# A change to a kernel

A Trainium2 kernel in raw Bass. Each change is traced through the code before it is run; then its result is given, and at the end why.

## The inputs

The reference program's inputs, by name, type and shape:

~~~text
L0_attn_hidden_states: float32 [8, 256, 256]
L0_attn_Wq: float32 [2048, 256]
L0_attn_Wk: float32 [8192, 256]
L0_attn_Wv: float32 [8192, 256]
L0_attn_conv_q: float32 [2048, 4]
L0_attn_conv_k: float32 [8192, 4]
L0_attn_conv_v: float32 [8192, 4]
L0_attn_Wf1: float32 [128, 256]
L0_attn_Wf2: float32 [2048, 128]
L0_attn_Wb: float32 [64, 256]
L0_attn_A_log: float32 [16]
L0_attn_dt_bias: float32 [2048]
L0_attn_Wg1: float32 [128, 256]
L0_attn_bg1: float32 [128]
L0_attn_Wg2: float32 [2048, 128]
L0_attn_bg2: float32 [2048]
L0_attn_onorm_w: float32 [128]
L0_attn_Wo: float32 [256, 2048]
L0_ffn_SU_ug: float32 [256]
L0_ffn_SU_dp: float32 [1024]
L0_ffn_Wscale_ug: float32 [2048]
L0_ffn_Wscale_dp: float32 [256]
L0_ffn_W_up: float32 [1024, 256]
L0_ffn_W_gate: float32 [1024, 256]
L0_ffn_W_down: float32 [256, 1024]
~~~

## The kernel

This version passes the check below. Parts that the changes do not touch are left out, as marked.

~~~python
from contextlib import ExitStack
import numpy as np
import concourse.bass as bass
from concourse import mybir
F32 = mybir.dt.float32
U32 = mybir.dt.uint32
ALU = mybir.AluOpType
ACT = mybir.ActivationFunctionType
P = 128
T = 256
D = 256
R = 4
INTER = 1024
SCALE = 128.0 ** -0.5
LN_SHIFT = 20
NBLK = 9
MUL, ADD, SUB, MAX = ALU.mult, ALU.add, ALU.subtract, ALU.max
C_ID, C_ONE, C_MEAN, C_RESET, C_BD, C_MD = 0, 128, 256, 384, 896, 928
# ... lines 19 to 22 left out
def constants():
# ... lines 24 to 33 left out
    ts, m = r % 8, (r % 32) // 8
# ... lines 35 to 48 left out
class Queue:
    def __init__(self, sem, serial=False):
        self.sem, self.n, self.items, self.last, self.seen = sem, 0, [], None, {}
        self.serial = serial
    def do(self, f):
        if self.serial and self.last is not None:
            self.wait(self.tok())
        self.last = [f, None]
        self.items.append(self.last)
    def tok(self):
        if self.last[1] is None:
            self.n += 1
            self.last[1] = (self.sem, 1, self.n)
        return self.last[1][0], self.last[1][2]
    def wait(self, *toks):
        for t in toks:
            if t is not None and self.seen.get(t[0].name, 0) < t[1]:
                self.seen[t[0].name] = t[1]
                self.items.append((t[0], t[1]))
    def flush(self):
        self.wait(self.tok())
# ... lines 70 to 77 left out
class Channel:
    def __init__(self, sem):
        self.sem, self.n = sem, 0
    def start(self, q, out, in_):
        self.n += 16
# ... lines 83 to 103 stand in the diff
    ctx = ExitStack()
    with ctx:
        def sem(name):
            return ctx.enter_context(nc.semaphore(name))
        pe, ac, dv, po, sp = (Queue(sem(f"s_{n}"), n in ("ac", "dv", "po")) for n in ("pe", "ac", "dv", "po", "sp"))
        chans = {}
        def dma(name, o, i):
            if name not in chans:
                chans[name] = Channel(sem(f"d_{name}"))
            return chans[name].start(sp, o, i)
# ... lines 114 to 124 left out
        bank = [ctx.enter_context(nc.psum_tensor(f"bank{i}", [P, 512], F32)) for i in range(8)]
        cs = ctx.enter_context(nc.sbuf_tensor("cs", [P, C_HAD], F32))
        ident = cs[:, C_ID:C_ID + P]
        ones = cs[:, C_ONE:C_ONE + P]
# ... lines 129 to 131 left out
        one_c = cs[:, C_SMALL + 2:C_SMALL + 3]
        def mm(o, l, r, start=True, stop=True):
            pe.do(lambda e: e.matmul(o, l, r, start=start, stop=stop, skip_group_check=True))
        def tr(o, i):
            pe.do(lambda e: e.transpose(o, i, ident))
        def act(o, i, f, bias=0.0, scale=1.0):
            if f == ACT.Copy:
                ac.do(lambda e: e.activation(o, i, f, scale=scale))
            else:
                ac.do(lambda e: e.activation(o, i, f, bias=bias, scale=scale))
        def tt(q, o, a, b, op):
            q.do(lambda e: e.tensor_tensor(o, a, b, op))
        def ts(q, o, a, s1, s2, op0, op1):
            if op1 is None:
                q.do(lambda e: e.tensor_scalar(o, a, s1, None, op0))
            else:
                q.do(lambda e: e.tensor_scalar(o, a, s1, s2, op0, op1))
        def stt(o, a, s, b, op0, op1):
            dv.do(lambda e: e.scalar_tensor_tensor(out=o, in0=a, scalar=s, in1=b, op0=op0, op1=op1))
# ... lines 151 to 169 left out
        def ffn(src, first):
            tctx = ExitStack()
            def sb(name, shape):
                return tctx.enter_context(nc.sbuf_tensor(f"{name}{int(first)}", shape, F32))
# ... lines 174 to 177 left out
            xn = sb("xn", [P, 4, D])
            xT = sb("xT", [P, 2, 512])
            x1 = sb("x1", [P, 2, 4, D])
# ... lines 181 to 207 left out
            if first:
                hd = sb("hd", [P, 2, P])
                had, nhad = hd[:, 0, :], hd[:, 1, :]
                pe.wait(t_wu, t_wd, dma("hd", hd[:, :, :], cst[:, C_HAD:C_END].rearrange("p (a c) -> p a c", a=2)))
# ... lines 212 to 231 left out
                sp.wait(t_wuh, t_wdh)
# ... lines 233 to 239 left out
                fg = sb("fg", [P, 2, 2, 512])
# ... lines 241 to 279 left out
            for n in range(NT):
                pr = n % 2
                if n + 1 < NT:
                    if n >= 1:
                        sp.wait(xfree)
# ... lines 285 to 314 left out
                sp.wait(xfree)
                dst = (x1_d if first else out).rearrange("(n j p) d -> n p j d", j=4, p=P)
# ... lines 317 to 343 left out
                sp.wait(ac.tok())
                dma(f"p{pr}", xnT_d[n], xT2[:, pr])
                dma(f"p{pr}", fg_d[n], fg[:, pr])
                x2tok[pr] = dma(f"p{pr}", beta_d.rearrange("(n j p) r -> n p j r", j=4, p=P)[n], bt[:, pr])
            barrier()
            for b in bfree:
                b.clear()
            tctx.close()
        def delta():
# ... lines 353 to 359 stand in the diff
            dtb = vc[:, H * 36:H * 37]
            bg2 = vc[:, H * 37:H * 38]
            alog = vc[:, H * 38:H * 39]
            onw = vc[:, H * 39:H * 39 + 1]
            posA = sb("posA", [P, H])
            negA = sb("negA", [P, H])
# ... lines 366 to 383 stand in the diff
            kexp = sb("kexp", [P, 2, 16, P])
            kdT = sb("kdT", [P, 2, 16, P])
            qn = sb("qn", [P, 2, 512])
            At = sb("At", [P, 2, 16, 32])
# ... lines 388 to 394 stand in the diff
            LZp = sb("LZp", [64, 32, 32])
            LT = sb("LT", [64, 256])
            Ztf = sb("Ztf", [P, 16, P])
            Zc = sb("Zc", [P, 16, 64])
            Ys = sb("Ys", [P, 8, 32])
            Y4 = sb("Y4", [P, 8, 64])
# ... lines 401 to 407 stand in the diff
            ac.wait(t_vc)
            act(posA[:, :], alog, ACT.Exp)
            dv.wait(t_vc, ac.tok())
            po.wait(ac.tok())
            ts(dv, negA[:, :], posA[:, :], -1.0, None, MUL, None)
            t_nega = dv.tok()
            zero(dv, Pd[:, :, :, :, :])
            zero(dv, Zc[:, :, :])
            zero(dv, Ztf[:, :, :])
            zero(po, LZ[:, :, :])
            t_zero = dv.tok()
            ac.wait(t_nega)
            sp.wait(t_zero)
# ... lines 421 to 440 stand in the diff
                tk["WO", s] = dma(f"WO{s % 2}", WO[:, s % 2, :], wo[h])
            def load_x(n):
                sp.wait(fr["xn"])
                dma("xn", xnT[:, :, :], xnT_d[n])
# ... lines 445 to 678 stand in the diff
                    s34 = bank[3][:, 0:480].rearrange("p (n c) -> p n c", n=4)
                    pd = Pd[:, b % 2]
                    dv.wait(t, fr["Pd"][b % 2])
                    def put(o, m, cols, d, c):
                        mk = cs[:, m:m + cols].bitcast(U32).rearrange("p (n c) -> p n c", c=c)
                        dv.do(lambda e: e.copy_predicated(o, mk, d.rearrange("p n (a c) -> p n a c", c=c)))
                    rows = pd.rearrange("p n i t -> p (n i) t")
                    dv.do(lambda e: e.copy_predicated(pd.rearrange("p n i t -> p n (i t)"),
                                                      cs[:, C_MD:C_M0].bitcast(U32).rearrange("p (n c) -> p n c", n=4),
                                                      src[:, :, 0:40]))
                    put(rows[:, :, 1:8:2], C_M0, 80, src[:, :, 40:60], 4)
                    put(pd.rearrange("p n i (a c b) -> p (n i a) c b", a=2, c=2)[:, :, 1, :], C_M1, 80,
# ... lines 691 to 697 stand in the diff
                       bd.unsqueeze(1).broadcast_to([P, 4, 4, 8]), MUL)
                    t_at = dv.tok()
                    ac.wait(t, t_pd)
                    ac.wait(fr["Pk"])
                    act(Pk[:, n, :].rearrange("p n (t i) -> p n i t", i=R), pd[:, :, 0:R, :], ACT.Copy)
                    fr["Pd"][b % 2] = ac.tok()
                    tk["Pk", s] = ac.tok()
                    for p in range(2):
                        q = slice(64 * p, 64 * p + 32)
                        act(E3[q, pr, n, :], s34[q, :, 0:32], ACT.Copy)
                    s4 = s34[0:64, :, 40:120].rearrange("p n (g c) -> p n g c", g=2)
                    act(E4[:, pr, n, :, :], s4[:, :, :, 0:32], ACT.Copy)
                    ac.wait(t_at)
                    for p in range(2):
                        q = slice(64 * p, 64 * p + 32)
                        act(At[q, pr, n, 16 * p + 8:16 * p + 16], s34[q, :, 32:40], ACT.Copy)
# ... lines 714 to 733 stand in the diff
                    sp.wait(tk["Pk", s])
                    fr["Pk"] = t = dma(f"m{pr}", m_d[pr].rearrange("n g r c -> (g r) n c"), Pk[:, :, :])
                    sp.wait(t, fr["LA"])
                    for i in range(R):
                        dma("la", LA[:, :, :].rearrange("l (t i) c -> l t i c", i=R)[:, :, i, :],
                            m_d[pr].rearrange("n g (i t) c -> (n g) i t c", i=R)[:, i])
                    bv = beta_d.rearrange("(m l t) (h i) -> m l t h i", l=64, t=8, i=R)
                    tk["LA", s] = dma("la", LB[:, :].rearrange("l (t i) -> l t i", i=R), bv[n, :, :, h, :])
                def solve():
                    po.wait(tk["LA", s], fr["LZ"])
# ... lines 744 to 757 left out
                    cp(po, LZp[:, :, :].rearrange("l r (i t) -> l r i t", i=R), zv)
                    po.flush()
                    cp(po, LA[:, :, :].rearrange("l c (i t) -> l c i t", i=R),
                       LZ[:, :, :].rearrange("l (t i) c -> l c i t", i=R))
                    tk["LZ", s] = po.tok()
                def back():
                    sp.wait(tk["LZ", s])
# ... lines 765 to 771 stand in the diff
                        for g in range(4):
                            k = slice(32 * g + 8 * i, 32 * g + 8 * i + 8)
                            tk["Ztf", s] = dma("zt", Ztf[k, :, 32 * g:32 * g + 32], rows(1, g, i))
# ... lines 775 to 785 stand in the diff
                        for c in range(8):
                            u = 8 * hb + c
                            for p in range(2):
                                mm(bk[64 * p + 32:64 * p + 64, 32 * c:32 * c + 32], E3[64 * p:64 * p + 32, pr, u, :],
# ... lines 790 to 814 left out
                    def third(hb=hb):
                        pe.wait(*tk["W"])
# ... lines 817 to 834 left out
            def stage_e(s):
                pr = s % 2
                steps = []
                o_b = bank[7]
                def rhs(hb, c):
                    u = 8 * hb + c
                    b = bank[5 + hb]
                    if c == 0:
                        pe.wait(tk["v", s], tk["kexp", s], tk["qn", s], tk["kdT", s], tk["Z", s, hb], *fr["pO"])
                        dv.wait(tk["egl", s])
                    else:
                        pe.wait(fr["S"][hb])
# ... lines 847 to 852 left out
                def solve(hb, c):
# ... lines 854 to 860 left out
                def update(hb, c):
# ... lines 862 to 864 left out
                    if c < 7:
                        mm(b[:, 2 * P:3 * P], kdT[:, pr, u, :], Us[:, hb, :])
                        dv.wait(pe.tok())
# ... lines 868 to 874 stand in the diff
                    mm(o, Us[:, hb, :], At[:, pr, u, :], True, c == 0)
                    if c:
                        mm(o, S[:, hb, c % 2, :], qn[:, pr, 32 * u:32 * u + 32], False, True)
                    if c == 7 and hb == 1:
                        tk["o", s] = pe.tok()
                        fr["Ztf"] = pe.tok()
                for c in range(8):
                    for f in (rhs, solve, update):
                        for hb in range(2):
                            if f is update and c:
                                pass
                            steps.append(lambda f=f, hb=hb, c=c: f(hb, c))
                return steps
# ... lines 888 to 897 stand in the diff
                    mm(bank[i][:, :], mean1, o2[:, :])
# ... lines 899 to 911 stand in the diff
                    if h == 0:
                        dv.wait(tk["x1", n])
                    for q in range(2):
                        i = a_bank()
                        for j in range(2):
                            t0 = P * (2 * q + j)
                            mm(bank[i][:, D * j:D * j + D], o2[:, t0:t0 + P], WO[:, s % 2, :])
                        dv.wait(pe.tok())
                        xv = x1[:, 2 * q:2 * q + 2, :].rearrange("p j d -> p (j d)")
# ... lines 921 to 927 stand in the diff
                        sp.wait(dv.tok())
                        sp.wait(dma("x2", x2_d.rearrange("(n j p) d -> n p j d", j=4, p=P)[n], x1[:, :, :]))
# ... lines 930 to 939 stand in the diff
        delta()
        ffn(x2_d, False)
        block = ctx.enter_context(nc.Block())
        @block.sync
        def _(e):
            sp.run(e)
        @block.tensor
        def _(e):
            pe.run(e)
        @block.scalar
        def _(e):
            ac.run(e)
        @block.vector
        def _(e):
            dv.run(e)
        @block.gpsimd
        def _(e):
            po.run(e)
def kernel(**a):
    from concourse import bacc
    from concourse.bass_utils import run_bass_kernel_spmd
    f = np.ascontiguousarray
    g = {k: np.asarray(v) for k, v in a.items()}
    B = g["L0_attn_hidden_states"].shape[0]
    H = g["L0_attn_A_log"].shape[0]
    def halves(w):
        return w.T.reshape(2, P, -1).transpose(1, 0, 2)
    L = "L0_attn_"
# ... lines 968 to 978 stand in the diff
    vec = np.concatenate([conv, g[L + "dt_bias"].reshape(H, P).T, g[L + "bg2"].reshape(H, P).T,
                          np.broadcast_to(g[L + "A_log"], (P, H)), g[L + "onorm_w"].reshape(P, 1)], 1)
    N = "L0_ffn_"
    fvec = np.concatenate([g[N + "SU_ug"].reshape(2, P).T, g[N + "SU_dp"].reshape(8, P).T,
# ... lines 983 to 989 stand in the diff
        "wd": g[N + "W_down"].T.reshape(8, P, D).transpose(1, 0, 2),
        "fvec": fvec,
        "wsd": np.broadcast_to(g[N + "Wscale_dp"], (P, D)),
# ... lines 993 to 1000 stand in the diff
    build(nc, aps.pop("x"), out, **aps, B=B, H=H)
    r = run_bass_kernel_spmd(nc, [{f"in_{k}": v for k, v in arrays.items()}], core_ids=[0])
    return r.results[0]["out_0"].reshape(B, T, D)
~~~

## The check

Each version is built for the chip and then run in the instruction-level simulator with its race detector on. The run must end, and the outputs must be finite and agree with the reference within bounds. A version can fail by a data race, a semaphore race, a deadlock, NaN or inf, wrong values, a read of memory that it has not written, or a refusal by the build. The simulator fills memory that was never written with NaN and refuses most reads of bytes that still belong to an earlier tile.

## Change 1, to the kernel above

~~~diff
--- before.py
+++ after.py
@@ -83,21 +83,14 @@
         q.do(lambda e: e.dma_start(out, in_))
         q.last[1] = (self.sem, 16, self.n)
         return self.sem, self.n
-def merge(a, b, start):
-    a, b = list(a), list(b)
-    na, nb, j = len(a), len(b), 0
-    first = int(na * start)
-    for i, f in enumerate(a):
+def merge(*threads):
+    order = []
+    for k, (steps, first, last) in enumerate(threads):
+        for i, f in enumerate(steps):
+            order.append((first + (last - first) * (i + 0.5) / len(steps), k, i, f))
+    for _, _, _, f in sorted(order, key=lambda o: o[:3]):
         f()
-        if i >= first:
-            upto = (i + 1 - first) * nb // max(1, na - first)
-            while j < upto:
-                b[j]()
-                j += 1
-    while j < nb:
-        b[j]()
-        j += 1
-def build(nc, x, out, wall, wo, vec, wf1, wg1, wb, bg1, wu, wd, fvec, wsd, cst, B, H):
+def build(nc, x, out, wkq, wv, wo, vec, wf1, wg1, wb, bg1, wu, wd, fvec, wsd, cst, B, H):
     NT = B * T // 512
     NS = NT * H
     TOK = B * T
@@ -353,7 +346,8 @@
             tctx = ExitStack()
             def sb(name, shape):
                 return tctx.enter_context(nc.sbuf_tensor(name, shape, F32))
-            W = sb("W", [P, 2, NBLK * P + P])
+            WK = sb("WK", [P, 11 * P])
+            WV = sb("WV", [P, 9 * P])
             WO = sb("WO", [P, 2, D])
             vc = sb("vc", [P, H * 4 * NBLK + 3 * H + 1])
             cw = vc[:, 0:H * 4 * NBLK]
@@ -366,18 +360,18 @@
             x1 = sb("x1m", [P, 4, D])
             xnT = sb("xnTm", [P, 2, 512])
             fg = sb("fgm", [P, 2, 512])
-            kq = sb("kq", [P, 64, 5, 8])
+            KQ = sb("KQ", [P, 2, 64, 5, 8])
             acc = sb("acc", [P, 2, 512])
+            sq = sb("sq", [P, 512])
+            rn = sb("rn", [P, 2, 512])
             sp_t = sb("sp_t", [P, 512])
             C = sb("C", [P, 512])
-            dif = sb("dif", [P, 4, 256])
-            Fl = sb("Fl", [P, 5, 256])
+            F0 = sb("F0", [P, 256])
+            Fl = sb("Fl", [P, 4, 512])
             Fe = sb("Fe", [P, 2, 512])
-            X = sb("X", [P, 4, 32, 5, 8])
-            X0 = sb("X0", [P, 32, 5, 4])
-            sq, rn = (X[:, i].rearrange("p g i t -> p (g i t)")[:, 0:1024].rearrange("p (a c) -> p a c", a=2)
-                      for i in (2, 3))
-            kdec = sb("kdec", [P, 16, P])
+            X = sb("X", [P, 4, 16, 5, 8])
+            X0 = sb("X0", [P, 16, 5, 4])
+            kdec = sb("kdec", [P, 8, P])
             Pd = sb("Pd", [P, 2, 4, 5, 8])
             Pk = sb("Pk", [P, 16, 32])
             V = sb("V", [P, 2, 16, P])
@@ -388,7 +382,7 @@
             E3 = sb("E3", [P, 2, 16, 32])
             E4 = sb("E4", [64, 2, 16, 2, 32])
             sg = sb("sg", [P, 2, 512])
-            egl = sb("egl", [P, 2, 16])
+            egl = sb("egl", [P, 3, 16])
             LA = sb("LA", [64, 32, 32])
             LB = sb("LB", [64, 32])
             LZ = sb("LZ", [64, 32, 32])
@@ -401,7 +395,6 @@
             Rs = sb("Rs", [P, 2, P])
             Us = sb("Us", [P, 2, P])
             S = sb("S", [P, 2, 2, P])
-            oS = sb("oS", [P, 512])
             o2 = sb("o2", [P, 512])
             rs = sb("rs", [P, 512])
             t_vc = dma("vc", vc[:, :], vec)
@@ -421,20 +414,22 @@
             dv.flush()
             pa = [[], []]
             pcount = [0]
-            fr = {"acc": [None] * 2, "sq": [None] * 2, "rn": [None] * 2, "W": None, "WO": [None] * 2,
-                  "xn": None, "x1": None, "set": [[], []], "X": None, "kq": [], "kdec": None, "pB": [],
-                  "Pd": [None] * 2, "Pk": None, "F": None, "dif": None, "Fe": None, "C": [], "LA": None,
-                  "LZ": None, "Ztf": None, "pD": [], "S": [None, None], "pO": [], "og": None, "oS": None}
+            fr = {"acc": [None] * 2, "sq": None, "rn": [None] * 2, "WK": None, "WV": None, "WO": [None] * 2,
+                  "xn": None, "set": [[], []], "X": [None] * 5, "kq": [[], []], "kdec": None, "pB": [],
+                  "Pd": [None] * 2, "Pk": None, "F": [], "LA": None, "LZ": None, "Ztf": None, "pD": [],
+                  "S": [None, None], "pO": [], "og": None}
             tk = {}
             def a_bank():
                 i = pcount[0] % 2
                 pcount[0] += 1
                 pe.wait(*pa[i])
                 return i
-            def load_w(s):
-                h = s % H
-                sp.wait(fr["W"])
-                tk["W", s] = dma("W", W[:, :, :], wall[h])
+            def load_wk(s):
+                sp.wait(fr["WK"])
+                tk["WK", s] = dma("WK", WK[:, :], wkq[s % H])
+            def load_wv(s):
+                sp.wait(fr["WV"])
+                tk["WV", s] = dma("WV", WV[:, :], wv[s % H])
             def load_wo(s):
                 h = s % H
                 sp.wait(fr["WO"][s % 2])
@@ -445,234 +440,247 @@
                 tk["xn", n] = dma("xn", fg[:, :, :], fg_d[n])
             def load_x1(n):
                 tk["x1", n] = dma("x1", x1[:, :, :], x1_d.rearrange("(n j p) d -> n p j d", j=4, p=P)[n])
-            load_w(0)
+            load_x(0)
+            load_wk(0)
+            load_wv(0)
             load_wo(0)
             load_wo(1)
-            load_x(0)
             load_x1(0)
             def stage_a(s):
-                h, n, pr = s % H, s // H, s % 2
-                wv = W[:, :, 0:NBLK * P]
-                wf2 = W[:, 0, NBLK * P:NBLK * P + P]
-                wg2 = W[:, 1, NBLK * P:NBLK * P + P]
-                v, own = V[:, pr].rearrange("p u (g i t) -> p (u g) i t", g=4, i=R), fr["set"][pr]
-                kqf = kq[:, :, :, :].rearrange("p g i t -> p (g i t)")
                 steps = []
                 tap = {}
-                def start():
-                    pe.wait(tk["W", s], tk["xn", n])
-                    for q in (ac, dv, po):
-                        q.wait(*own)
-                steps.append(start)
-                def project(b):
+                blocks = [(s - 1, b) for b in range(5, NBLK) if s] + [(s, b) for b in range(5) if s < NS]
+                def project(j):
+                    u, b = blocks[j]
+                    h, n = u % H, u // H
+                    if b == 5:
+                        pe.wait(tk["WV", u])
+                    if b == 0:
+                        if u and u % H == 0:
+                            load_x(n)
+                        pe.wait(tk["WK", u], tk["xn", n])
                     i = a_bank()
                     for hf in range(2):
-                        mm(bank[i][:, :], wv[:, hf, P * b:P * b + P], xnT[:, hf, :], hf == 0, hf == 1)
+                        w = WK[:, (5 * hf + b) * P:(5 * hf + b + 1) * P] if b < 5 else \
+                            WV[:, (4 * hf + b - 5) * P:(4 * hf + b - 4) * P]
+                        mm(bank[i][:, :], w, xnT[:, hf, :], hf == 0, hf == 1)
                     t = pe.tok()
-                    a = acc[:, b % 2, :]
-                    ac.wait(t, fr["acc"][b % 2])
+                    a = acc[:, j % 2, :]
+                    ac.wait(t, fr["acc"][j % 2])
                     w = cw[:, (h * NBLK + b) * 4:(h * NBLK + b) * 4 + 4]
                     act(a, bank[i][:, :], ACT.Copy, scale=w[:, 3:4])
                     dv.wait(t, ac.tok())
                     av = a.rearrange("p (b t) -> p b t", b=2)
                     bv = bank[i][:, :].rearrange("p (b t) -> p b t", b=2)
-                    for j in (2, 1, 0):
-                        k = 3 - j
-                        if j < 2:
-                            dv.flush()
-                        stt(av[:, :, k:T], bv[:, :, 0:T - k], w[:, j:j + 1], av[:, :, k:T], MUL, ADD)
+                    for m in (2, 1, 0):
+                        k = 3 - m
+                        stt(av[:, :, k:T], bv[:, :, 0:T - k], w[:, m:m + 1], av[:, :, k:T], MUL, ADD)
                     pa[i] = [dv.tok()]
-                    tap[b] = dv.tok()
-                def silu(b):
+                    tap[j] = dv.tok()
+                def silu(j):
+                    u, b = blocks[j]
                     if b == 0:
-                        ac.wait(*fr["kq"])
-                    ac.wait(tap[b])
-                    dst = kq[:, :, b, :] if b < 5 else v[:, :, b - 5, :]
-                    act(dst, acc[:, b % 2, :].rearrange("p (g t) -> p g t", t=8), ACT.Silu)
-                    fr["acc"][b % 2] = ac.tok()
-                    if b == 4:
-                        tk["kqs", s] = ac.tok()
-                    if b == 8:
-                        tk["v", s] = ac.tok()
-                for b in range(NBLK + 1):
-                    if b < NBLK:
-                        steps.append(lambda b=b: project(b))
-                    if b >= 1:
-                        steps.append(lambda b=b: silu(b - 1))
+                        ac.wait(*fr["kq"][u % 2])
+                    if b == 5:
+                        ac.wait(*fr["set"][u % 2])
+                    ac.wait(tap[j])
+                    if b < 5:
+                        dst = KQ[:, u % 2, :, b, :]
+                    else:
+                        dst = V[:, u % 2].rearrange("p u (g i t) -> p (u g) i t", g=4, i=R)[:, :, b - 5, :]
+                    act(dst, acc[:, j % 2, :].rearrange("p (g t) -> p g t", t=8), ACT.Silu)
+                    fr["acc"][j % 2] = ac.tok()
+                    tk["kqs" if b < 5 else "v", u] = ac.tok()
+                def gate_in(u):
+                    h = u % H
+                    i = a_bank()
+                    mm(bank[i][:, :], WV[:, 8 * P:9 * P], fg[:, 1, :])
+                    fr["WV"] = fr["xn"] = pe.tok()
+                    dv.wait(pe.tok(), *fr["set"][u % 2])
+                    ts(dv, sg[:, u % 2, :], bank[i][:, :], bg2[:, h:h + 1], -80.0, ADD, MAX)
+                    pa[i] = [dv.tok()]
+                    tk["sg", u] = dv.tok()
+                    if u + 1 < NS:
+                        load_wv(u + 1)
+                def gate_out(u):
+                    g = sg[:, u % 2, :]
+                    ac.wait(tk["sg", u])
+                    act(g, g, ACT.Exp, scale=-1.0)
+                    dv.wait(ac.tok())
+                    ts(dv, g, g, 1.0, None, ADD, None)
+                    dv.do(lambda e: e.reciprocal(g, g))
+                    tk["sg", u] = dv.tok()
+                for j in range(len(blocks) + 1):
+                    if j < len(blocks):
+                        steps.append(lambda j=j: project(j))
+                    if j >= 1:
+                        steps.append(lambda j=j: silu(j - 1))
+                    if s and j == 3:
+                        steps.append(lambda: gate_in(s - 1))
+                steps.append(lambda: ac.do(lambda e: e.preload_act_table_set("natural_log_exp_and_others")))
+                if s == NS:
+                    return steps + [lambda: gate_out(s - 1)]
+                h, pr = s % H, s % 2
+                nA, pA = negA[:, h:h + 1], posA[:, h:h + 1]
+                kq = KQ[:, pr]
+                kqf = kq.rearrange("p g i t -> p (g i t)")
                 def decay():
                     i = a_bank()
-                    mm(bank[i][:, :], wf2, fg[:, 0, :])
+                    mm(bank[i][:, :], WK[:, 10 * P:11 * P], fg[:, 0, :])
+                    fr["WK"] = pe.tok()
                     t = pe.tok()
-                    ac.wait(t, fr["Fe"], *fr["C"])
-                    act(Fe[:, 0, :], bank[i][:, :], ACT.Abs, bias=dtb[:, h:h + 1])
+                    e = rn[:, 0, :]
+                    ac.wait(t, fr["rn"][0])
+                    act(e, bank[i][:, :], ACT.Abs, bias=dtb[:, h:h + 1])
                     ta = ac.tok()
-                    dv.wait(t, ta, *fr["C"])
+                    dv.wait(t, ta)
                     ts(dv, sp_t[:, :], bank[i][:, :], dtb[:, h:h + 1], 0.0, ADD, MAX)
-                    pa[i] = [ta, dv.tok()]
-                    ac.wait(ta)
-                    act(Fe[:, 0, :], Fe[:, 0, :], ACT.Exp, scale=-1.0)
-                    ac.flush()
-                    act(Fe[:, 0, :], Fe[:, 0, :], ACT.Ln, bias=one_c)
-                    dv.flush()
+                    pa[i] = [dv.tok()]
+                    act(e, e, ACT.Exp, scale=-1.0)
+                    act(e, e, ACT.Ln, bias=one_c)
                     dv.wait(ac.tok())
-                    tt(dv, sp_t[:, :], sp_t[:, :], Fe[:, 0, :], ADD)
-                    dv.flush()
+                    tt(dv, sp_t[:, :], sp_t[:, :], e, ADD)
+                    fr["rn"][0] = dv.tok()
                     dv.do(lambda e: e.tensor_tensor_scan(C[:, :], cs[:, C_RESET:C_RESET + 512], sp_t[:, :],
                                                          0.0, MUL, ADD))
                     tk["C", s] = dv.tok()
-                def gate():
-                    i = a_bank()
-                    mm(bank[i][:, :], wg2, fg[:, 1, :])
-                    fr["W"] = fr["xn"] = pe.tok()
-                    dv.wait(pe.tok())
-                    g = sg[:, pr, :]
-                    ts(dv, g, bank[i][:, :], bg2[:, h:h + 1], -80.0, ADD, MAX)
-                    pa[i] = [dv.tok()]
-                    ac.wait(dv.tok())
-                    act(g, g, ACT.Exp, scale=-1.0)
-                    dv.wait(ac.tok())
-                    ts(dv, g, g, 1.0, None, ADD, None)
-                    dv.flush()
-                    dv.do(lambda e: e.reciprocal(g, g))
-                    tk["sg", s] = dv.tok()
                     if s + 1 < NS:
-                        load_w(s + 1)
-                        if (s + 1) % H == 0:
-                            load_x((s + 1) // H)
+                        load_wk(s + 1)
                 def norm(j):
                     c = kqf[:, 512 * j:512 * j + 512]
-                    ac.wait(fr["sq"][j % 2], fr["X"])
-                    act(sq[:, j % 2, :], c, ACT.Square)
+                    ac.wait(fr["sq"])
+                    act(sq[:, :], c, ACT.Square)
                     i = a_bank()
                     pe.wait(ac.tok())
-                    mm(bank[i][:, :], ones, sq[:, j % 2, :])
-                    fr["sq"][j % 2] = pe.tok()
+                    mm(bank[i][:, :], ones, sq[:, :])
+                    fr["sq"] = pe.tok()
                     dv.wait(pe.tok())
                     r = rn[:, j % 2, :]
                     ts(dv, r, bank[i][:, :], 1e-24, None, MAX, None)
                     pa[i] = [dv.tok()]
                     ac.wait(dv.tok())
                     act(r, r, ACT.Ln, scale=float(2 ** LN_SHIFT))
-                    ac.flush()
                     act(r, r, ACT.Exp, scale=-0.5, bias=shift_c)
                     tk["rn", j] = ac.tok()
                 def scale(j):
                     c = kqf[:, 512 * j:512 * j + 512]
                     dv.wait(tk["rn", j])
                     tt(dv, c, c, rn[:, j % 2, :], MUL)
-                    if j == 4:
-                        tk["kq", s] = dv.tok()
-                steps.append(lambda: ac.wait(tk["kqs", s]))
+                    fr["rn"][j % 2] = dv.tok()
+                    tk["kq", s] = dv.tok()
+                def factors(l):
+                    if l == 0:
+                        ac.wait(tk["C", s], *fr["F"])
+                        act(Fe[:, 0, :], C[:, :], ACT.Exp, scale=nA)
+                        act(egl[:, s % 3, :], C[:, 31:512:32], ACT.Exp, scale=nA)
+                        act(F0[:, :], sp_t[:, 1:512:2], ACT.Exp, scale=nA)
+                        tk["F", 0] = tk["egl", s] = ac.tok()
+                        return
+                    d = rn[:, l % 2, :]
+                    dv.wait(fr["rn"][l % 2])
+                    if l < 5:
+                        b = 1 << l
+                        cv = C[:, :].rearrange("p (n b) -> p n b", b=2 * b)
+                        tt(dv, d.rearrange("p (n b) -> p n b", b=2 * b), cv,
+                           cv[:, :, b - 1:b].broadcast_to([P, 256 // b, 2 * b]), SUB)
+                        ac.wait(dv.tok())
+                        dvw = d.rearrange("p (n a b) -> p n a b", a=2, b=b)
+                        fvw = Fl[:, l - 1, :].rearrange("p (n a b) -> p n a b", a=2, b=b)
+                        act(fvw[:, :, 0, :], dvw[:, :, 0, :], ACT.Exp, scale=pA)
+                        act(fvw[:, :, 1, :], dvw[:, :, 1, :], ACT.Exp, scale=nA)
+                    else:
+                        cv = C[:, :].rearrange("p (n t) -> p n t", t=32)
+                        tt(dv, d.rearrange("p (n t) -> p n t", t=32),
+                           cv[:, :, 31:32].broadcast_to([P, 16, 32]), cv, SUB)
+                        ac.wait(dv.tok())
+                        act(Fe[:, 1, :], d, ACT.Exp, scale=nA)
+                    tk["F", l] = ac.tok()
+                    fr["rn"][l % 2] = ac.tok()
                 steps.append(decay)
                 for j in range(6):
                     if j < 5:
                         steps.append(lambda j=j: norm(j))
-                    if j == 0:
-                        steps.append(gate)
+                    if j == 0 and s:
+                        steps.append(lambda: gate_out(s - 1))
                     if j >= 1:
                         steps.append(lambda j=j: scale(j - 1))
+                for l in range(6):
+                    steps.append(lambda l=l: factors(l))
                 return steps
             def stage_b(s):
                 h, pr = s % H, s % 2
-                nA, pA = negA[:, h:h + 1], posA[:, h:h + 1]
+                kq = KQ[:, pr]
                 steps = []
-                def whole():
-                    ac.wait(tk["C", s])
-                    act(Fe[:, 0, :], C[:, :], ACT.Exp, scale=nA)
-                    t_e = ac.tok()
-                    act(egl[:, pr, :], C[:, 31:512:32], ACT.Exp, scale=nA)
-                    po.wait(tk["C", s], fr["Fe"])
-                    cv = C[:, :].rearrange("p (n t) -> p n t", t=32)
-                    tt(po, Fe[:, 1, :].rearrange("p (n t) -> p n t", t=32),
-                       cv[:, :, 31:32].broadcast_to([P, 16, 32]), cv, SUB)
-                    ac.wait(po.tok())
-                    act(Fe[:, 1, :], Fe[:, 1, :], ACT.Exp, scale=nA)
-                    tk["egl", s] = ac.tok()
-                    dv.wait(t_e)
+                def query():
+                    dv.wait(tk["kq", s], tk["F", 0], *fr["set"][pr])
                     stt(qn[:, pr, :].rearrange("p (g t) -> p g t", t=8), kq[:, :, 4, :], -1.0,
                         Fe[:, 0, :].rearrange("p (g t) -> p g t", t=8), MUL, MUL)
                     tk["qn", s] = dv.tok()
-                def spread():
-                    po.wait(tk["egl", s], tk["kq", s], fr["kdec"])
+                def spread(hb, what):
+                    po.wait(tk["F", 0], tk["F", 5], tk["kq", s], *fr["set"][pr])
                     def scaled(o, f):
-                        tt(po, o.rearrange("p u (g i t) -> p (u g) i t", g=4, i=R), kq[:, :, 0:R, :],
-                           f.rearrange("p (g t) -> p g t", t=8).unsqueeze(2).broadcast_to([P, 64, R, 8]), MUL)
-                    scaled(kdec[:, :, :], Fe[:, 1, :])
-                    tk["kdec", s] = po.tok()
-                    scaled(kexp[:, pr], Fe[:, 0, :])
-                    tk["kexp", s] = po.tok()
-                    fr["Fe"] = po.tok()
+                        f = f[:, T * hb:T * hb + T].rearrange("p (g t) -> p g t", t=8)
+                        tt(po, o.rearrange("p u (g i t) -> p (u g) i t", g=4, i=R),
+                           kq[:, 32 * hb:32 * hb + 32, 0:R, :], f.unsqueeze(2).broadcast_to([P, 32, R, 8]), MUL)
+                    if what == 0:
+                        po.wait(fr["kdec"])
+                        scaled(kdec[:, :, :], Fe[:, 1, :])
+                        tk["kdec", hb] = po.tok()
+                    else:
+                        scaled(kexp[:, pr, 8 * hb:8 * hb + 8], Fe[:, 0, :])
+                        tk["kexp", s] = po.tok()
                 def turn(j):
                     i = a_bank()
-                    pe.wait(tk["kdec", s])
+                    pe.wait(tk["kdec", j // 2])
                     for c in range(4):
-                        u = 4 * j + c
-                        tr(bank[i][:, P * c:P * c + P], kdec[:, u, :])
-                    if j == 3:
+                        tr(bank[i][:, P * c:P * c + P], kdec[:, 4 * (j % 2) + c, :])
+                    if j % 2:
                         fr["kdec"] = pe.tok()
-                    ac.wait(pe.tok())
+                    ac.wait(pe.tok(), *fr["set"][pr])
                     act(kdT[:, pr, 4 * j:4 * j + 4, :].rearrange("p n d -> p (n d)"), bank[i][:, :], ACT.Copy)
                     pa[i] = [ac.tok()]
                     tk["kdT", s] = ac.tok()
-                def factors(hb):
-                    c = C[:, T * hb:T * hb + T]
-                    po.wait(tk["C", s], fr["F"])
-                    for l in range(1, 5):
-                        b = 1 << l
-                        cv = c.rearrange("p (n b) -> p n b", b=2 * b)
-                        tt(po, dif[:, l - 1, :].rearrange("p (n b) -> p n b", b=2 * b), cv,
-                           cv[:, :, b - 1:b].broadcast_to([P, T // (2 * b), 2 * b]), SUB)
-                    ac.wait(po.tok(), tk["C", s], fr["X"])
-                    act(Fl[:, 0, 0:128], sp_t[:, T * hb + 1:T * hb + T:2], ACT.Exp, scale=nA)
-                    tk["F", 0] = ac.tok()
-                    for l in range(1, 5):
-                        b = 1 << l
-                        dvw = dif[:, l - 1, :].rearrange("p (n a b) -> p n a b", a=2, b=b)
-                        fvw = Fl[:, l, :].rearrange("p (n a b) -> p n a b", a=2, b=b)
-                        act(fvw[:, :, 0, :], dvw[:, :, 0, :], ACT.Exp, scale=pA)
-                        act(fvw[:, :, 1, :], dvw[:, :, 1, :], ACT.Exp, scale=nA)
-                        tk["F", l] = ac.tok()
-                    fr["F"] = ac.tok()
-                    if hb == 1:
-                        fr["C"] = [ac.tok(), po.tok()]
-                def levels(hb, l):
-                    kk = kq[:, 32 * hb:32 * hb + 32]
-                    dv.wait(tk["F", l], tk["kq", s], fr["X"])
+                def levels(q, l):
+                    kk = kq[:, 16 * q:16 * q + 16]
+                    dv.wait(tk["F", l], tk["kq", s], fr["X"][l])
                     if l == 0:
-                        f = Fl[:, 0, 0:128].rearrange("p (g t) -> p g t", t=4)
-                        tt(dv, X0[:, :, :, :], kk[:, :, :, 1:8:2], f.unsqueeze(2).broadcast_to([P, 32, 5, 4]), MUL)
+                        f = F0[:, 64 * q:64 * q + 64].rearrange("p (g t) -> p g t", t=4)
+                        tt(dv, X0[:, :, :, :], kk[:, :, :, 1:8:2], f.unsqueeze(2).broadcast_to([P, 16, 5, 4]), MUL)
                     else:
-                        f = Fl[:, l, :].rearrange("p (g t) -> p g t", t=8)
-                        tt(dv, X[:, l - 1], kk, f.unsqueeze(2).broadcast_to([P, 32, 5, 8]), MUL)
+                        f = Fl[:, l - 1, 128 * q:128 * q + 128].rearrange("p (g t) -> p g t", t=8)
+                        tt(dv, X[:, l - 1], kk, f.unsqueeze(2).broadcast_to([P, 16, 5, 8]), MUL)
                     tk["X", l] = dv.tok()
-                def products(u):
-                    ii, hb, gb = u % 4, u // 8, (u % 8) * 4
-                    if ii == 0:
-                        pe.wait(*fr["pB"])
-                    pe.wait(tk["X", 4], tk["X", 0])
-                    def keys(x):
-                        return x[:, 0:R, :].rearrange("p i t -> p (i t)")
-                    for g in range(4):
-                        o = bank[2][32 * g:32 * g + 32, 100 * ii:100 * ii + 100]
-                        k0 = kq[:, 32 * hb + gb + g]
-                        x1_, x2_ = X[:, 0, gb + g], X[:, 1, gb + g]
-                        mm(o[:, 0:40], keys(k0), k0.rearrange("p i t -> p (i t)"))
-                        mm(o[:, 40:60], keys(k0), X0[:, gb + g].rearrange("p i t -> p (i t)"))
-                        mm(o[:, 60:80], keys(x1_), x1_.rearrange("p i (a c b) -> p (i a) c b", a=2, c=2)[:, :, 1, :])
-                        mm(o[:, 80:100], keys(x2_), x2_[:, :, 4:8])
-                    for p in range(2):
-                        x3_, y3_ = X[:, 2, gb + 2 * p], X[:, 2, gb + 2 * p + 1]
-                        mm(bank[3][64 * p:64 * p + 32, 120 * ii:120 * ii + 40], keys(x3_),
-                           y3_.rearrange("p i t -> p (i t)"))
-                    for p in range(2):
-                        mm(bank[3][32 * p:32 * p + 32, 120 * ii + 40:120 * ii + 120], keys(X[:, 3, gb + p]),
-                           X[:, 3, gb + 2:gb + 4].rearrange("p g i t -> p (g i t)"))
-                    if u % 8 == 7:
-                        fr["X"] = pe.tok()
-                    if u == 15:
-                        fr["kq"] = [pe.tok(), tk["kexp", s], tk["qn", s]]
-                    if ii == 3:
-                        evacuate(u // 4, pe.tok())
+                def keys(x):
+                    return x[:, 0:R, :].rearrange("p i t -> p (i t)")
+                def products(q, l):
+                    if l == 0:
+                        pe.wait(tk["kq", s], *fr["pB"])
+                    pe.wait(tk["X", l])
+                    for ii in range(4):
+                        gb = 4 * ii
+                        o3 = bank[3][:, 120 * ii:120 * ii + 120]
+                        for g in range(4):
+                            o = bank[2][32 * g:32 * g + 32, 100 * ii:100 * ii + 100]
+                            k0 = kq[:, 16 * q + gb + g]
+                            x = X[:, max(l - 1, 0), gb + g]
+                            if l == 0:
+                                mm(o[:, 0:40], keys(k0), k0.rearrange("p i t -> p (i t)"))
+                                mm(o[:, 40:60], keys(k0), X0[:, gb + g].rearrange("p i t -> p (i t)"))
+                            elif l == 1:
+                                mm(o[:, 60:80], keys(x),
+                                   x.rearrange("p i (a c b) -> p (i a) c b", a=2, c=2)[:, :, 1, :])
+                            elif l == 2:
+                                mm(o[:, 80:100], keys(x), x[:, :, 4:8])
+                        for p in range(2):
+                            if l == 3:
+                                mm(o3[64 * p:64 * p + 32, 0:40], keys(X[:, 2, gb + 2 * p]),
+                                   X[:, 2, gb + 2 * p + 1].rearrange("p i t -> p (i t)"))
+                            if l == 4:
+                                mm(o3[32 * p:32 * p + 32, 40:120], keys(X[:, 3, gb + p]),
+                                   X[:, 3, gb + 2:gb + 4].rearrange("p g i t -> p (g i t)"))
+                    fr["X"][l] = pe.tok()
+                    if l == 4:
+                        evacuate(q, pe.tok())
                 def evacuate(b, t):
                     n = slice(4 * b, 4 * b + 4)
                     src = bank[2][:, 0:400].rearrange("p (n c) -> p n c", n=4)
@@ -691,7 +699,7 @@
                         src[:, :, 60:80], 2)
                     put(rows[:, :, 4:8], C_M2, 80, src[:, :, 80:100], 4)
                     t_pd = dv.tok()
-                    dv.flush()
+                    dv.wait(*fr["set"][pr])
                     bd = cs[:, C_BD:C_BD + 32].rearrange("p (g t) -> p g t", g=4)
                     tt(dv, At[:, pr, n, :].rearrange("p n (g t) -> p n g t", g=4),
                        pd[:, :, 4, :].unsqueeze(2).broadcast_to([P, 4, 4, 8]),
@@ -714,20 +722,26 @@
                     act(At[0:64, pr, n, 16:32].rearrange("p n (g t) -> p n g t", g=2), s4[:, :, :, 32:40], ACT.Copy)
                     fr["pB"] = [t_pd, ac.tok()]
                     tk["At", s] = ac.tok()
-                steps.append(whole)
-                steps.append(lambda: factors(0))
-                for l in range(5):
-                    steps.append(lambda l=l: levels(0, l))
-                steps.append(spread)
-                for u in range(16):
-                    if u == 8:
-                        steps.append(lambda: factors(1))
-                        for l in range(5):
-                            steps.append(lambda l=l: levels(1, l))
-                    steps.append(lambda u=u: products(u))
-                for j in range(4):
-                    steps.append(lambda j=j: turn(j))
-                return steps
+                def done():
+                    fr["kq"][pr] = [pe.tok(), tk["kexp", s], tk["qn", s]]
+                    fr["F"] = [tk["kexp", s], tk["qn", s], tk["X", 4]]
+                steps.append(lambda: spread(0, 0))
+                steps.append(lambda: spread(0, 1))
+                steps.append(query)
+                for q in range(4):
+                    for l in range(5):
+                        steps.append(lambda q=q, l=l: levels(q, l))
+                    for l in range(5):
+                        steps.append(lambda q=q, l=l: products(q, l))
+                    if q == 0:
+                        steps.append(lambda: turn(0))
+                        steps.append(lambda: turn(1))
+                        steps.append(lambda: spread(1, 0))
+                        steps.append(lambda: spread(1, 1))
+                    if q == 2:
+                        steps.append(lambda: turn(2))
+                        steps.append(lambda: turn(3))
+                return steps + [done]
             def stage_c(s):
                 h, n, pr = s % H, s // H, s % 2
                 def send():
@@ -765,7 +779,14 @@
                     for q in range(2):
                         t = dma(f"z{pr}", z_d[pr, q].rearrange("n g r c -> (n g) r c"), (LZp, LA)[q][:, :, :])
                     fr["LZ"] = fr["LA"] = t
-                    sp.wait(t, fr["Ztf"])
+                    tk["zd", s] = t
+                return [send, solve, back]
+            def stage_d(s):
+                pr = s % 2
+                steps = []
+                bk = bank[4]
+                def fetch():
+                    sp.wait(tk["zd", s], fr["Ztf"])
                     def rows(q, g, i):
                         return z_d[pr, q, :, g].rearrange("n (t i) c -> i t n c", i=R)[i]
                     for i in range(R):
@@ -775,11 +796,7 @@
                         for g, c in ((0, 0), (1, 32), (2, 0)):
                             k = slice(32 * g + 8 * i, 32 * g + 8 * i + 8)
                             tk["Zc", s] = dma("zc", Zc[k, :, c:c + 32], rows(0, g, i))
-                return [send, solve, back]
-            def stage_d(s):
-                pr = s % 2
-                steps = []
-                bk = bank[4]
+                steps.append(fetch)
                 for hb in range(2):
                     def first(hb=hb):
                         pe.wait(tk["Ztf", s], tk["Zc", s], tk["At", s], *fr["pD"])
@@ -868,7 +885,7 @@
                         if c == 0:
                             ts(dv, S[:, hb, 1, :], b[:, 2 * P:3 * P], -1.0, None, MUL, None)
                         else:
-                            stt(S[:, hb, (c + 1) % 2, :], S[:, hb, c % 2, :], egl[:, pr, u:u + 1], b[:, 2 * P:3 * P],
+                            stt(S[:, hb, (c + 1) % 2, :], S[:, hb, c % 2, :], egl[:, s % 3, u:u + 1], b[:, 2 * P:3 * P],
                                 MUL, SUB)
                         fr["S"][hb] = dv.tok()
                     o = o_b[:, 32 * u:32 * u + 32]
@@ -888,10 +905,8 @@
             def stage_f(s):
                 h, n, pr = s % H, s // H, s % 2
                 def square():
-                    ac.wait(tk["o", s], fr["oS"])
-                    act(oS[:, :], bank[7][:, :], ACT.Copy, scale=SCALE)
+                    ac.wait(tk["o", s], fr["og"])
                     act(o2[:, :], bank[7][:, :], ACT.Square, scale=SCALE)
-                    fr["pO"] = [ac.tok()]
                 def rstd():
                     i = a_bank()
                     pe.wait(ac.tok())
@@ -899,13 +914,11 @@
                     ac.wait(pe.tok())
                     act(rs[:, :], bank[i][:, :], ACT.Ln, bias=eps_c)
                     pa[i] = [ac.tok()]
-                    ac.flush()
                     act(rs[:, :], rs[:, :], ACT.Exp, scale=-0.5)
-                    dv.wait(ac.tok(), tk["sg", s], fr["og"])
-                    tt(dv, oS[:, :], oS[:, :], rs[:, :], MUL)
-                    dv.flush()
-                    stt(o2[:, :], oS[:, :], onw, sg[:, pr, :], MUL, MUL)
-                    fr["oS"] = dv.tok()
+                    dv.wait(ac.tok(), pe.tok(), tk["sg", s])
+                    stt(o2[:, :], bank[7][:, :], SCALE, rs[:, :], MUL, MUL)
+                    fr["pO"] = [dv.tok()]
+                    stt(o2[:, :], o2[:, :], onw, sg[:, pr, :], MUL, MUL)
                     fr["set"][pr] = [tk["o", s], dv.tok()]
                 def project():
                     pe.wait(dv.tok(), tk["WO", s])
@@ -921,7 +934,7 @@
                         tt(dv, xv, bank[i][:, :], xv, ADD)
                         pa[i] = [dv.tok()]
                     fr["WO"][s % 2] = pe.tok()
-                    fr["og"] = fr["oS"] = pe.tok()
+                    fr["og"] = pe.tok()
                     if s + 2 < NS:
                         load_wo(s + 2)
                     if h == H - 1:
@@ -930,10 +943,15 @@
                         if n + 1 < NT:
                             load_x1(n + 1)
                 return [square, rstd, project]
-            for s in range(NS + 1):
-                main = stage_a(s) + stage_b(s) + stage_c(s) if s < NS else []
-                tail = stage_d(s - 1) + stage_e(s - 1) + stage_f(s - 1) if s else []
-                merge(main, tail, 0.4)
+            for s in range(NS + 2):
+                threads = []
+                if s <= NS:
+                    threads.append((stage_a(s), 0.0, 1.0))
+                if 1 <= s <= NS:
+                    threads.append((stage_b(s - 1) + stage_c(s - 1), 0.0, 0.55))
+                if s >= 2:
+                    threads.append((stage_d(s - 2) + stage_e(s - 2) + stage_f(s - 2), 0.0, 0.97))
+                merge(*threads)
             barrier()
             tctx.close()
         ffn(x, True)
@@ -968,11 +986,12 @@
     wq = g[L + "Wq"].reshape(H, 1, P, D)
     wk = g[L + "Wk"].reshape(H, R, P, D)
     wv = g[L + "Wv"].reshape(H, R, P, D)
-    blocks = np.concatenate([wk, wq, wv], 1).reshape(H, NBLK * P, D)
-    proj = blocks.transpose(0, 2, 1).reshape(H, 2, P, NBLK * P).transpose(0, 2, 1, 3)
     wf2 = g[L + "Wf2"].reshape(H, P, P).transpose(0, 2, 1)
     wg2 = g[L + "Wg2"].reshape(H, P, P).transpose(0, 2, 1)
-    wall = np.concatenate([proj, np.stack([wf2, wg2], 2)], 3)
+    def lhs(w):
+        return w.reshape(H, -1, D).transpose(0, 2, 1).reshape(H, 2, P, -1).transpose(0, 2, 1, 3).reshape(H, P, -1)
+    wkq = np.concatenate([lhs(np.concatenate([wk, wq], 1)), wf2], 2)
+    wvg = np.concatenate([lhs(wv), wg2], 2)
     wo = g[L + "Wo"].reshape(D, H, P).transpose(1, 2, 0)
     conv = np.concatenate([g[L + "conv_k"].reshape(H, R, P, 4), g[L + "conv_q"].reshape(H, 1, P, 4),
                            g[L + "conv_v"].reshape(H, R, P, 4)], 1).transpose(2, 0, 1, 3).reshape(P, -1)
@@ -983,7 +1002,7 @@
                            g[N + "Wscale_ug"].reshape(16, P).T], 1)
     arrays = {
         "x": g[L + "hidden_states"].reshape(B * T, D),
-        "wall": wall, "wo": wo, "vec": vec,
+        "wkq": wkq, "wv": wvg, "wo": wo, "vec": vec,
         "wf1": halves(g[L + "Wf1"]), "wg1": halves(g[L + "Wg1"]), "wb": halves(g[L + "Wb"]),
         "bg1": g[L + "bg1"].reshape(P, 1),
         "wu": np.concatenate([halves(g[N + "W_up"]), halves(g[N + "W_gate"])], 2),
@@ -993,8 +1012,6 @@
         "cst": constants(),
     }
     arrays = {k: f(v) for k, v in arrays.items()}
-    wall_shape = arrays["wall"].shape
-    assert wall_shape == (H, P, 2, NBLK * P + P)
     nc = bacc.Bacc("TRN2", target_bir_lowering=False, num_devices=1)
     aps = {k: nc.dram_tensor(f"in_{k}", v.shape, F32, kind="ExternalInput").ap() for k, v in arrays.items()}
     out = nc.dram_tensor("out_0", [B * T, D], F32, kind="ExternalOutput").ap()
~~~

### Trace

1. The diff in order, without judgement.
   - `merge` now sorts steps by fractional position. `build` takes `wkq`, `wv`.
   - `W` splits into `WK` (11P) and `WV` (9P). `KQ` has two slots. `sq`, `rn`, `F0` are new, and `dif` and `oS` go. `X`, `X0`, `kdec` are halved, `Fl` is widened, `egl` has three slots.
   - `fr` and the loaders are recut.
   - `stage_a(s)` does V blocks of s-1, K/Q of s, `gate_in`, an activation-table preload, decay, norms and factors.
   - `stage_b` works in quarters over banks 2 and 3.
   - The z reads move from `back` to `fetch` in `stage_d`.
   - `stage_f` reads bank 7 from the vector queue. The main loop has three threads. The host packs new weights.

2. Space, in floats per partition: weights 2560 to 2560; KQ +2560, sq +512, rn +1024, F0 +256, Fl +768, egl +16; dif -1024, X -2560, X0 -320, kdec -1024, oS -512. The total is -304, so it shrinks.

3. Weight layout. `lhs` gives [H,P,2*5P] for K/Q, then `wf2`. The read `(5*hf+b)*P` at hf=1, b=4 is column 9P, and `wf2` is at 10P. For V, `(4*hf+b-5)*P` at hf=1, b=8 is 7P and `wg2` is at 8P. Both match.

4. Can the queues wait in a cycle? `tok()` attaches to an instruction already recorded, so each wait points backward in one total order. `merge` keeps each thread's order, since positions rise with i. No cycle can form. A missing key is the other risk: b(s-1) needs `tk["kq"]` and `tk["F",l]` from iteration s-1, and e(s-2) needs `tk["v",s-2]`, set by a(s-1). All exist.

5. Removed flushes. `do` on ac, dv and po inserts `self.wait(self.tok())` before every instruction, so Ln after Exp and the chained `stt` stay ordered on their own queue.

6. `Fe`, `F0`, `Fl`: does a(s) overwrite them while b(s-1) reads? A middle iteration of `stage_a` has 38 steps: 18 for projection and silu, gate_in, preload, decay, 11 in the norm group, 6 factors. `factors(0)` is index 32, position 0.855. `done` of b(s-1) lies below 0.55, so `fr["F"]` is fresh: `[tk["kexp", s], tk["qn", s], tk["X", 4]]`. The last Pool reader, the last query reader and the last level reader on dv are all named. Ordered.

7. `sp_t` and `C`. Their only readers are now in `factors`. Decay does `dv.wait(t, ta)`, and `ta` is an ac completion after every earlier factor on that serial queue. The overwrite is ordered.

8. `rn` serves three uses. Decay takes slot 0 with `ac.wait(t, fr["rn"][0])`, the ac token of l=4. `norm(0)` writes slot 0 on dv after decay's add. `norm(1)` writes slot 1, last read on ac at l=5: its `dv.wait(pe.tok())` follows `pe.wait(ac.tok())` after a later Square. `factors(1)` waits for scale(3), and `factors(3)` for the ac read of l=1. Each reuse has a chain.

9. `KQ`. b(s-1) reads slot (s-1)%2 while a(s) writes slot s%2. At u=2, `ac.wait(*fr["kq"][0])` holds b(0)'s `done` tokens: a pe token after all products, kexp and qn. The dv level reads precede the pe waits on X. Closed.

10. `X` by quarters. For q=0, levels write 16 groups and products read gb+g up to 15. `levels(1,l)` waits for `fr["X"][l]`, set by `products(0,l)`. For q=3, kq groups 48 to 63 are read. Banks 2 and 3 wait for `fr["pB"]` at l=0, before either is written; bank 3 is first written at l=3, later in the same tensor queue, where the Trainium skill (TensorE) says matmuls start and complete in program order. Each group is one start matmul, so cleared bits harm no open sum.

11. `kdec` holds 8 chunks. `turn(0)`, `turn(1)` read it, then `spread(1,0)` waits for `fr["kdec"]` from `turn(1)`. The next stage waits for `turn(3)`. Index `4*(j%2)+c` reaches 7, which fits.

12. The old `start` step waited for `own` on three queues. Who covers the writers now? V has the wait in silu at b==5, sg in `gate_in`, qn in `query`, kexp in `spread`, kdT in `turn`, At before its dv multiply. E3 and E4 are written by ac before `ac.wait(t_at)`, with no wait of their own. `evacuate` does `ac.wait(t, t_pd)`; t is a pe token behind `tk["X",4]`, which dv issued after `query` waited for `fr["set"][pr]`. That value is from f(s-2), run one iteration before b(s). The removed wait is covered.

13. `egl`: a(s) writes s%3 while e(s-2) reads another slot. Slot s%3 was last read by e(s-3) on serial dv, before `tk["C",s]`, which the writer awaits.

14. Loads. `load_x` runs in project j=4, after `gate_in` at j=3 set `fr["xn"]`; K/Q, decay, V and gate of the old head precede that token. `load_wk` follows decay's `fr["WK"]`, and `load_wv` follows `gate_in`, which comes after `project(3)`, b=8. At s=NS the four V blocks still reach j==3.

15. `z_d`. `fetch(s-2)` reads slot s%2 in iteration s; `back(s)` writes it in iteration s+1. Its sp queue waits for `tk["LZ",s]`, which descends from LA, Pk, ac and pe products placed after pe waited for Ztf and Zc. The reads have landed. `fetch` itself waits for `tk["zd"]`, the full count on its channel, and for `fr["Ztf"]`.

16. Bank 7 and `o2`. ac squares bank 7; dv then waits for `ac.tok(), pe.tok()` before reading bank 7 and overwriting `o2`, so neither the mean matmul nor the ac read overlaps it. The operation has one PSUM tensor input, legal for VectorE by the Trainium skill (PSUM). The next `pe.wait(*fr["pO"])` covers that read. `rs` is next written after this wait and `fr["og"]`. The value stays o*SCALE*rs*onw*sg.

17. `preload_act_table_set` is a new call whose result passes through `ac.do` and receives an increment. The run method is left out; the Trainium skill does not say how the builder treats it. Nothing printed contradicts it.

18. Weighing: no unordered access, stale slot or missing token remains. The riskiest new access is ac writing E3/E4 without its own set wait, closed by `dv.wait(tk["kq", s], tk["F", 0], *fr["set"][pr])` through X and pe. The residual doubt is the preload call and the left-out lines. The forecast is a pass.

Verdict before the run: it passes the check (chance of passing: 82 in 100).

### Result

The version passed the check.

## Why change 1 passed

A near version failed with a data race:

~~~text
RaceCondition: Single-core race (core 0)
WRITE(Ztf) without proper synchronization with prior op READ(Ztf) which is PE instruction #1343, but this WRITE is only synchronized with PE instructions through #1339. The current op is SDMA packets on HWDGE queue of SP (qSPDynamicHW) engines 0,1,2,3,4,5,6,7 (#89 on engine 0).
Prior Instruction I-4670 :  PE Matmult out=[dt.float32@bank5_set+128:[[512, 128], [1, 128]]] in=[dt.float32@Rs_set:[[256, 128], [1, 128]], dt.float32@Ztf_set+512:[[2048, 128], [1, 128]]] start_tensor_calc=True stop_tensor_calc=True tile_size=(128, 128) tile_position=(0, 0)  update:S[s_pe]++1
[cut]
~~~

From that version to this one:

~~~diff
--- before.py
+++ after.py
@@ -780,5 +780,12 @@
                         t = dma(f"z{pr}", z_d[pr, q].rearrange("n g r c -> (n g) r c"), (LZp, LA)[q][:, :, :])
                     fr["LZ"] = fr["LA"] = t
-                    sp.wait(t, fr["Ztf"])
+                    tk["zd", s] = t
+                return [send, solve, back]
+            def stage_d(s):
+                pr = s % 2
+                steps = []
+                bk = bank[4]
+                def fetch():
+                    sp.wait(tk["zd", s], fr["Ztf"])
                     def rows(q, g, i):
                         return z_d[pr, q, :, g].rearrange("n (t i) c -> i t n c", i=R)[i]
@@ -790,9 +797,5 @@
                             k = slice(32 * g + 8 * i, 32 * g + 8 * i + 8)
                             tk["Zc", s] = dma("zc", Zc[k, :, c:c + 32], rows(0, g, i))
-                return [send, solve, back]
-            def stage_d(s):
-                pr = s % 2
-                steps = []
-                bk = bank[4]
+                steps.append(fetch)
                 for hb in range(2):
                     def first(hb=hb):
~~~

The easiest place to break was the reuse of the single `Ztf` buffer. `fr["Ztf"]` holds whatever PE token stage e last recorded, so `sp.wait(tk["zd", s], fr["Ztf"])` protects the buffer only if the previous stage e has already been recorded.

In the near version this wait and the writes stood in `back`. In iteration s, `back(s-1)` is the last of 53 b/c steps, at 0.55*52.5/53, about 0.545. Stage e(s-2) sets the token in its last step, which cannot come before about 0.903. The wait therefore took the token of e(s-3).

The message shows this: the SP write of `Ztf` was ordered only through PE #1339, while #1343 still read it, likely a stage e solve matmul. Its source line is left out.

Now `fetch` opens `stage_d`. For set s-2 it runs in iteration s, after e(s-3) was fully recorded in iteration s-1, so the token is fresh.

The original kernel also had the wait in `back`. There `merge(main, tail, 0.4)` ran `back` as the 69th and last main step, likely with only closing stage f steps left. The rule is from the code: a token covers only work recorded before it is read. The race itself comes from the message.

The trace in hindsight. The forecast was right, but the trace only touched the deciding point. Step 15 says `fetch` waits for `fr["Ztf"]` without asking which set's token that is, and step 18 names E3/E4 as the riskiest access.

Step 7 is false in "Their only readers are now in `factors`": decay's `tt` add and `tensor_tensor_scan` also read `sp_t`. Both are on the serial vector queue, so the ordering stands.

The counts recompute: -304 floats, 38 steps, index 32 and 0.855. Step 17 rested on left-out handling of `preload_act_table_set`; the result settles that the build and simulator accept it here. Its behaviour on a chip is not run.

To carry over. When a change reorders interleaved stages in a generator that keeps "last reader" tokens, check for each shared single buffer that the previous reader is recorded before the next writer fetches its token, not merely that a wait is present.
